# Non-local attention block with 1x1 convolutions, batch norm and residual

A Trainium2 kernel in raw Bass, and a series of changes to it. Each change is traced through the code, then its result is given.

The kernel streams images through tiles of 128 query rows, eight tiles per image, and Tensor, Scalar, Vector and Pool each run a software-pipelined `step` of their own, at fixed lags from one another. Tensor projects theta, phi and g, scores each tile into `ps_scores`, transposes the scaled probabilities through `ps_flip`, sums them against `g_parts` in `ps_y` and applies the output convolution in `ps_misc`. Scalar does the exponentials and the copies out of PSUM, Vector the row maxima, the low halves and the residual sums, Pool the scaling of probabilities and the high/low splits, and Sync most of the loads, the restacks and the stores. Operands are kept as high and low parts to preserve precision. Counting semaphores order all engines, and the expected counts are worked out from the tile, half and image indices.

## The inputs

The reference program's inputs, by name, type and shape:

~~~text
x: float32 [8, 128, 32, 32]
L0_conv_w_g: float32 [64, 128]
L0_conv_b_g: float32 [64]
L0_conv_w_theta: float32 [64, 128]
L0_conv_b_theta: float32 [64]
L0_conv_w_phi: float32 [64, 128]
L0_conv_b_phi: float32 [64]
L0_conv_w_out: float32 [128, 64]
L0_conv_b_out: float32 [128]
L0_conv_bn_gamma: float32 [128]
L0_conv_bn_beta: float32 [128]
L0_conv_bn_mean: float32 [128]
L0_conv_bn_var: float32 [128]
~~~

## The kernel

This version passes the check below.

~~~python
def build_nonlocal_attention(nc, x, w_tp_t, w_g_t, w_out_t, channel_vectors, out):
    from contextlib import ExitStack
    import concourse.bass as bass
    from concourse import mybir
    F32 = mybir.dt.float32
    F32R = mybir.dt.float32r
    F16 = mybir.dt.float16
    ALU = mybir.AluOpType
    ACT = mybir.ActivationFunctionType
    AX = mybir.AxisListType
    B, C, H, W = x.shape
    N = H * W
    CI = w_g_t.shape[1]
    P = 128
    BANK = 512
    EPS = 1e-5
    PROB_SCALE = 2.0 ** 15
    G_TOP = 2.0 ** 14
    G_LEAST = 1e-30
    MT = N // P
    TILES = B * MT
    HALF_TILES = BANK // P
    HALVES = TILES // HALF_TILES
    PER_IMAGE = N // BANK
    STEPS = 2 * MT
    LAG = 4
    FIRST_G_LATER = 3
    STACKS = 6
    PROB_RING = 4
    WARM_UP = 10
    LAST_PIECES = (slice(0, BANK - P), slice(BANK - P, BANK))
    FIRST_ORDER = ((0, 0), (1, 0), (1, 1), (0, 1))
    assert (C, CI, MT, PER_IMAGE, HALF_TILES) == (P, P // 2, 8, 2, 4) and B % 2 == 0
    x_v = x.rearrange("b c h w -> c b (h w)")
    out_v = out.rearrange("b c h w -> c b (h w)")
    with ExitStack() as ctx:
        def sbuf(name, shape, dt):
            return ctx.enter_context(nc.sbuf_tensor(name, shape, dt))
        def psum(name, shape, dt=F32):
            return ctx.enter_context(nc.psum_tensor(name, shape, dt))
        def sem(name):
            return ctx.enter_context(nc.semaphore(name))
        w_tp = sbuf("w_tp", [P, 4 * CI], F32)
        wg = sbuf("wg", [P, CI], F32)
        w_tp_hi = sbuf("w_tp_hi", [P, P], F32R)
        w_tp_lo = sbuf("w_tp_lo", [P, P], F32R)
        wout = sbuf("wout", [P, C + 1], F32)
        vec = sbuf("vec", [P, 8], F32)
        ident = sbuf("ident", [P, P], F32)
        warm = sbuf("warm", [P, P], F32)
        table_probe = sbuf("table_probe", [P, 1], F32)
        bn = sbuf("bn", [P, 8], F32)
        BIAS_TP, BIAS_TT, BIAS_PP, B_OUT, GAMMA, BETA, MEAN, VAR = (vec[:, i:i + 1] for i in range(8))
        VAR_EPS, STD, RSTD, INV, MEAN_INV, BETA_SHIFT, BIAS_SUM, SHIFT = (bn[:, i:i + 1] for i in range(8))
        x_in = [sbuf(f"x_in{i}", [P, N], F32) for i in range(2)]
        x_hi = sbuf("x_hi", [P, N], F32R)
        x_lo = sbuf("x_lo", [P, N], F32R)
        qk = sbuf("qk", [P, N], F32)
        hi = sbuf("hi", [P, N], F32R)
        lo = sbuf("lo", [P, N], F32R)
        theta_hl = [sbuf(f"theta_hl{i}", [P, N], F32R) for i in range(2)]
        phi_hh = [sbuf(f"phi_hh{i}", [P, N], F32R) for i in range(2)]
        phi_ll = [sbuf(f"phi_ll{i}", [P, N], F32R) for i in range(2)]
        g_channels = sbuf("g_channels", [P, BANK], F32)
        g_raw = sbuf("g_raw", [P, MT, CI], F32)
        g_scaled = sbuf("g_scaled", [P, MT, CI], F32)
        g_parts = [sbuf(f"g_parts{i}", [P, MT, 2 * CI], F16) for i in range(2)]
        g_peak = sbuf("g_peak", [P, 2], F32)
        g_peak_all = sbuf("g_peak_all", [P, 2], F32)
        g_unit = sbuf("g_unit", [P, 2], F32)
        g_factor = sbuf("g_factor", [P, 2], F32)
        y_unit = sbuf("y_unit", [P, 2], F32)
        resid = [sbuf(f"resid{i}", [P, N], F32) for i in range(2)]
        probs = [sbuf(f"probs{i}", [P, N], F32) for i in range(PROB_RING)]
        neg_max = sbuf("neg_max", [P, STEPS], F32)
        row_sum = sbuf("row_sum", [P, STEPS], F32)
        inv_sum = sbuf("inv_sum", [P, STEPS], F32)
        pt_hi = [sbuf(f"pt_hi{i}", [P, MT, BANK], F16) for i in range(2)]
        pt_lo = [sbuf(f"pt_lo{i}", [P, MT, BANK], F16) for i in range(2)]
        y_norm = sbuf("y_norm", [P, BANK], F32)
        ps_scores = [psum(f"ps_scores{i}", [P, N]) for i in range(2)]
        ps_flip = [psum(f"ps_flip{i}", [P, BANK]) for i in range(2)]
        ps_y = psum("ps_y", [P, BANK])
        ps_misc = psum("ps_misc", [P, BANK])
        w_tp_in = sem("w_tp_in")
        w_g_in = sem("w_g_in")
        w_out_in = sem("w_out_in")
        vectors_in = sem("vectors_in")
        x_arrived = [[sem(f"x_arrived{i}{c}") for c in range(PER_IMAGE)] for i in range(2)]
        stacked = [sem(f"stacked{i}") for i in range(2)]
        stored = [sem(f"stored{i}") for i in range(2)]
        ident_zero = sem("ident_zero")
        ident_ready = sem("ident_ready")
        warm_ready = sem("warm_ready")
        bn_step = sem("bn_step")
        bn_std = sem("bn_std")
        g_bias_ready = sem("g_bias_ready")
        shift_ready = sem("shift_ready")
        first_proj = sem("first_proj")
        first_hi = sem("first_hi")
        first_lo = sem("first_lo")
        w_hi_ready = sem("w_hi_ready")
        w_lo_ready = sem("w_lo_ready")
        x_hi_ready = sem("x_hi_ready")
        x_lo_ready = sem("x_lo_ready")
        proj_ready = sem("proj_ready")
        proj_out = sem("proj_out")
        hi_ready = sem("hi_ready")
        lo_ready = sem("lo_ready")
        g_ready = sem("g_ready")
        g_channels_out = sem("g_channels_out")
        g_flipped = sem("g_flipped")
        g_out = sem("g_out")
        g_peak_ready = sem("g_peak_ready")
        g_peak_everywhere = sem("g_peak_everywhere")
        g_unit_ready = sem("g_unit_ready")
        g_factor_ready = sem("g_factor_ready")
        g_hi_ready = sem("g_hi_ready")
        g_scaled_ready = sem("g_scaled_ready")
        g_split = sem("g_split")
        resid_ready = sem("resid_ready")
        scores_ready = sem("scores_ready")
        max_ready = sem("max_ready")
        probs_ready = sem("probs_ready")
        flipped = sem("flipped")
        pt_hi_ready = sem("pt_hi_ready")
        pt_lo_ready = sem("pt_lo_ready")
        y_ready = sem("y_ready")
        inv_sum_ready = sem("inv_sum_ready")
        probs_scaled = sem("probs_scaled")
        y_unit_ready = sem("y_unit_ready")
        y_scaled = sem("y_scaled")
        conv_ready = sem("conv_ready")
        result_ready = sem("result_ready")
        block = ctx.enter_context(nc.Block())
        def tile_at(it, k):
            return it * STEPS + k
        def half_at(it, k):
            return it * (STEPS // HALF_TILES) + k // HALF_TILES
        def image_at(it, k):
            return it * (STEPS // MT) + k // MT
        def exists(index, count):
            return not isinstance(index, int) or 0 <= index < count
        def wait(eng, semaphore, value):
            if not isinstance(value, int) or value > 0:
                eng.wait_ge(semaphore, value)
        def tile_is(it, k, t):
            return isinstance(it, int) and tile_at(it, k) == t
        def is_first(image):
            return isinstance(image, int) and image == 0
        def g_step(image, j):
            return j + FIRST_G_LATER if is_first(image) else j
        def run_steps(eng, step, head=MT):
            turns = (TILES - head - MT) // STEPS
            for k in range(head):
                step(0, k)
            with eng.Fori(0, turns) as it:
                for k in range(head, head + STEPS):
                    step(it, k)
            for k in range(head, TILES - turns * STEPS + LAG):
                step(turns, k)
        @block.sync
        def _(sp):
            def load_x(b, r):
                for c in range(PER_IMAGE):
                    cols = slice(c * BANK, (c + 1) * BANK)
                    src = x_v[:, b, cols] if isinstance(b, int) else x_v[:, bass.ds(b, 1), cols]
                    sp.dma_start(x_in[r][:, cols], src).then_inc(x_arrived[r][c], 16)
            load_x(0, 0)
            sp.dma_start(wg[:, :], w_g_t).then_inc(w_g_in, 16)
            sp.dma_start(wout[0:CI, :], w_out_t).then_inc(w_out_in, 16)
            sp.dma_start(wout[CI:P, :], w_out_t).then_inc(w_out_in, 16)
            load_x(1, 1)
            def store(it, k):
                h = half_at(it, k)
                if not exists(h, HALVES):
                    return
                part = (k // HALF_TILES) % PER_IMAGE
                ring = (k // MT) % 2
                sp.wait_ge(result_ready, h + 1)
                cols = slice(part * BANK, (part + 1) * BANK)
                dst = out_v[:, image_at(it, k), cols] if isinstance(h, int) else \
                    out_v[:, bass.ds(image_at(it, k), 1), cols]
                sp.dma_start(dst, resid[ring][:, cols]).then_inc(stored[ring], 16)
            def restack(target, to, source, start, r):
                sp.dma_start(target[to:to + CI, :].bitcast(F32),
                             source[start:start + CI, :].bitcast(F32)).then_inc(stacked[r], 16)
            def image(it, k):
                b, r = image_at(it, k), (k // MT) % 2
                store(it, k - 2 * MT + HALF_TILES)
                if exists(b + 2, B):
                    sp.wait_ge(g_ready, b + 1)
                    sp.wait_ge(resid_ready, b + 1)
                    load_x(b + 2, r)
                if exists(b + 1, B):
                    sp.wait_ge(hi_ready, b + 1)
                    restack(theta_hl[1 - r], 0, hi, 0, 1 - r)
                    restack(phi_hh[1 - r], 0, hi, CI, 1 - r)
                    restack(phi_hh[1 - r], CI, hi, CI, 1 - r)
                store(it, k - MT)
                if exists(b + 1, B):
                    sp.wait_ge(lo_ready, 2 * b + 2)
                    restack(theta_hl[1 - r], CI, lo, 0, 1 - r)
                    restack(phi_ll[1 - r], 0, lo, CI, 1 - r)
                    restack(phi_ll[1 - r], CI, lo, CI, 1 - r)
            image(0, 0)
            image(0, MT)
            with sp.Fori(1, B // 2 - 1) as it:
                image(it, 0)
                image(it, MT)
            image(B // 2 - 1, 0)
            image(B // 2 - 1, MT)
            store(B // 2, -2 * MT + HALF_TILES)
            store(B // 2, -MT)
            for n, piece in enumerate(LAST_PIECES):
                sp.wait_ge(result_ready, HALVES + n)
                cols = slice(N - BANK + piece.start, N - BANK + piece.stop)
                sp.dma_start(out_v[:, B - 1, cols], resid[1][:, cols]).then_inc(stored[1], 16)
            sp.wait_ge(stored[0], 16 * HALVES // 2)
            sp.wait_ge(stored[1], 16 * (HALVES // 2 + 1))
        @block.gpsimd
        def _(pool):
            nc.gpsimd.memset(ident[:, :], 0.0).then_inc(ident_zero, 1)
            pool.wait_ge(ident_zero, 1)
            nc.gpsimd.affine_select(out=ident[:, :], in_=ident[:, :], compare_op=ALU.not_equal, fill=1.0,
                                    base=0, pattern=[[-1, P]], channel_multiplier=1).then_inc(ident_ready, 1)
            level = pool.alloc_register("level")
            def hold(semaphore, value):
                if not isinstance(value, int):
                    pool.reg_mov(level, value)
                    pool.wait_ge(ident_ready, 1)
                    pool.wait_ge(semaphore, level)
                elif value > 0:
                    pool.wait_ge(semaphore, value)
            def step(it, k):
                b, j, r = image_at(it, k), k % MT, k // MT % 2
                t = tile_at(it, k - 1)
                if exists(t, TILES):
                    p = probs[(k - 1) % PROB_RING]
                    at = (k - 1) % STEPS
                    hold(inv_sum_ready, t + 1)
                    nc.gpsimd.tensor_scalar(out=p[:, :], in0=p[:, :], scalar1=inv_sum[:, at:at + 1],
                                            scalar2=1.0, op0=ALU.mult, op1=ALU.mult).then_inc(probs_scaled, 1)
                if tile_is(it, k, 1):
                    spread_peak(0, 0)
                if j == g_step(b, 0) and exists(b, B):
                    hold(g_factor_ready, b + 1)
                    nc.gpsimd.tensor_scalar(out=g_parts[r][:, :, 0:CI], in0=g_raw[:, :, :],
                                            scalar1=g_factor[:, r:r + 1], scalar2=1.0,
                                            op0=ALU.mult, op1=ALU.mult).then_inc(g_hi_ready, 1)
                    nc.gpsimd.tensor_scalar(out=g_scaled[:, :, :], in0=g_raw[:, :, :],
                                            scalar1=g_factor[:, r:r + 1], scalar2=1.0,
                                            op0=ALU.mult, op1=ALU.mult).then_inc(g_scaled_ready, 1)
                if j == g_step(b, 1) and exists(b, B):
                    hold(g_hi_ready, b + 1)
                    hold(g_scaled_ready, b + 1)
                    nc.gpsimd.tensor_tensor(g_parts[r][:, :, CI:2 * CI], g_scaled[:, :, :],
                                            g_parts[r][:, :, 0:CI], ALU.subtract).then_inc(g_split, 1)
                if j == 2 and exists(b + 1, B):
                    hold(proj_out, 2 * b + 2)
                    if exists(b - 1, B) or not isinstance(b, int):
                        hold(stacked[r], it * 16 * STACKS + 16 * STACKS * ((k // MT + 1) // 2))
                    nc.gpsimd.tensor_scalar(out=hi[:, :], in0=qk[:, :], scalar1=1.0, scalar2=0.0,
                                            op0=ALU.mult, op1=ALU.add).then_inc(hi_ready, 1)
                if j in (3, 4) and exists(b + 1, B):
                    cols = slice((j - 3) * BANK, (j - 2) * BANK)
                    hold(hi_ready, b + 1)
                    nc.gpsimd.tensor_tensor(lo[:, cols], qk[:, cols], hi[:, cols].bitcast(F32),
                                            ALU.subtract).then_inc(lo_ready, 1)
                if j == 5 and exists(b + 2, B):
                    hold(g_ready, b + 2)
                    split_x(it * 16 + 16 * (k // STEPS + 2), r, 0)
                if j in (6, 7) and exists(b + 2, B):
                    split_x(b + 2, r, j - 5)
                if j == 1 and exists(b, B):
                    hold(shift_ready, 1)
                    for c in range(PER_IMAGE):
                        hold(x_arrived[r][c], it * 16 + 16 * (k // STEPS + 1))
                    hold(stored[r], it * 16 * PER_IMAGE + 16 * PER_IMAGE * (k // STEPS))
                    nc.gpsimd.tensor_scalar(out=resid[r][:, :], in0=x_in[r][:, :], scalar1=SHIFT, scalar2=1.0,
                                            op0=ALU.add, op1=ALU.mult).then_inc(resid_ready, 1)
                if j == 7 and exists(b + 1, B):
                    spread_peak(b + 1, 1 - r)
            def split_x(count, r, part):
                if part == 0:
                    for c in range(PER_IMAGE):
                        hold(x_arrived[r][c], count)
                    nc.gpsimd.tensor_scalar(out=x_hi[:, :], in0=x_in[r][:, :], scalar1=1.0, scalar2=0.0,
                                            op0=ALU.mult, op1=ALU.add).then_inc(x_hi_ready, 1)
                else:
                    cols = slice((part - 1) * BANK, part * BANK)
                    hold(x_hi_ready, count)
                    nc.gpsimd.tensor_tensor(x_lo[:, cols], x_in[r][:, cols], x_hi[:, cols].bitcast(F32),
                                            ALU.subtract).then_inc(x_lo_ready, 1)
            def spread_peak(b, r):
                hold(g_peak_ready, b + 1)
                nc.gpsimd.partition_all_reduce(g_peak_all[:, r:r + 1], g_peak[:, r:r + 1], P,
                                               bass.bass_isa.ReduceOp.max).then_inc(g_peak_everywhere, 1)
            theta_phi = w_tp[:, CI:3 * CI]
            pool.wait_ge(w_tp_in, 16)
            nc.gpsimd.tensor_scalar(out=w_tp_hi[:, :], in0=theta_phi, scalar1=1.0, scalar2=0.0,
                                    op0=ALU.mult, op1=ALU.add).then_inc(w_hi_ready, 1)
            pool.wait_ge(w_hi_ready, 1)
            nc.gpsimd.tensor_tensor(w_tp_lo[:, :], theta_phi, w_tp_hi[:, :].bitcast(F32),
                                    ALU.subtract).then_inc(w_lo_ready, 1)
            split_x(16, 1, 0)
            split_x(1, 1, 1)
            split_x(1, 1, 2)
            run_steps(pool, step, head=STEPS)
        @block.scalar
        def _(act):
            def evacuate_g(b, source, target):
                wait(act, g_split, b)
                nc.scalar.activation(target, source, ACT.Copy).then_inc(g_out, 1)
            def scale_y(h, r, source, cols):
                act.wait_ge(y_ready, h + 1)
                nc.scalar.activation(y_norm[:, cols], source, ACT.Copy,
                                     scale=y_unit[:, r:r + 1]).then_inc(y_scaled, 1)
            act.dma_start(w_tp[:, :], w_tp_t).then_inc(w_tp_in, 16)
            act.dma_start(vec[:, :], channel_vectors).then_inc(vectors_in, 16)
            act.wait_ge(bn_step, 1)
            nc.scalar.activation(STD, VAR_EPS, ACT.Sqrt).then_inc(bn_std, 1)
            act.wait_ge(bn_std, 1)
            nc.scalar.activation(table_probe[:, :], STD, ACT.Exp)
            for n, (is_phi, c) in enumerate(FIRST_ORDER):
                cols = slice(c * BANK, (c + 1) * BANK)
                target, bias = ((theta_hl[0], BIAS_TT), (phi_hh[0], BIAS_PP))[is_phi]
                act.wait_ge(first_proj, n + 1)
                nc.scalar.activation(target[:, cols], ps_scores[1 - is_phi][:, cols], ACT.Identity,
                                     bias=bias).then_inc(first_hi, 1)
            act.wait_ge(g_ready, 1)
            evacuate_g(0, ps_flip[0][:, :], g_raw[:, :, :].rearrange("p t c -> p (t c)"))
            def step(it, k):
                image, j = image_at(it, k), k % MT
                if j in (1, 2) and exists(image + 1, B):
                    c = j - 1
                    act.wait_ge(proj_ready, 2 * image + c + 1)
                    wait(act, lo_ready, 2 * image)
                    nc.scalar.activation(qk[:, c * BANK:(c + 1) * BANK], ps_misc[:, :], ACT.Identity,
                                         bias=BIAS_TP).then_inc(proj_out, 1)
                h = half_at(it, k - 10)
                if j % HALF_TILES == 2 and exists(h, HALVES - 2):
                    act.wait_ge(y_unit_ready, image_at(it, k - 10) + 1)
                    scale_y(h, (k - 10) // MT % 2, ps_y[:, :], slice(0, BANK))
                if tile_is(it, k, TILES + 1):
                    scale_y(HALVES - 2, 1, ps_y[:, :], slice(0, BANK))
                if j == 4 and exists(image + 1, B):
                    act.wait_ge(g_ready, image + 2)
                    nc.scalar.activation(g_channels[:, :], ps_misc[:, :], ACT.Copy).then_inc(g_channels_out, 1)
                if j == 5 and exists(image + 1, B):
                    act.wait_ge(g_flipped, image + 1)
                    evacuate_g(image + 1, ps_misc[:, :].rearrange("p (a c i) -> p a c i", c=PER_IMAGE, i=CI),
                               g_raw[:, :, :].rearrange("p (c a) i -> p a c i", c=PER_IMAGE))
                t = tile_at(it, k - 2)
                if exists(t, TILES):
                    slot, ring = (k - 2) % HALF_TILES, (k - 2) // HALF_TILES % 2
                    if slot == 0:
                        wait(act, y_ready, half_at(it, k - 2) - 1)
                    for c in range(2):
                        act.wait_ge(flipped, 2 * t + c + 1)
                        nc.scalar.activation(
                            pt_hi[ring][:, c * HALF_TILES:(c + 1) * HALF_TILES, slot * P:(slot + 1) * P],
                            ps_flip[c][:, :].rearrange("p (a n) -> p a n", n=P),
                            ACT.Copy, scale=PROB_SCALE).then_inc(pt_hi_ready, 1)
                t = tile_at(it, k)
                if exists(t, TILES):
                    act.wait_ge(max_ready, t + 1)
                    wait(act, flipped, 2 * (t - PROB_RING) + 2)
                    nc.scalar.activation(probs[k % PROB_RING][:, :], ps_scores[k % 2][:, :], ACT.Exp,
                                         bias=neg_max[:, k % STEPS:k % STEPS + 1],
                                         accum_out=row_sum[:, k % STEPS:k % STEPS + 1]).then_inc(probs_ready, 1)
            run_steps(act, step)
            act.wait_ge(conv_ready, HALVES - 1)
            scale_y(HALVES - 1, 1, ps_y[:, LAST_PIECES[0]], LAST_PIECES[0])
            scale_y(HALVES, 1, ps_scores[0][:, 0:P], LAST_PIECES[1])
        @block.vector
        def _(dve):
            nc.vector.memset(warm[:, :], 0.0).then_inc(warm_ready, 1)
            dve.wait_ge(vectors_in, 16)
            nc.vector.tensor_scalar(out=VAR_EPS, in0=VAR, scalar1=EPS, scalar2=None,
                                    op0=ALU.add).then_inc(bn_step, 1)
            dve.wait_ge(bn_std, 1)
            nc.vector.reciprocal(RSTD, STD).then_inc(bn_step, 1)
            dve.wait_ge(bn_step, 2)
            nc.vector.tensor_tensor(INV, GAMMA, RSTD, ALU.mult).then_inc(bn_step, 1)
            dve.wait_ge(bn_step, 3)
            nc.vector.tensor_tensor(MEAN_INV, MEAN, INV, ALU.mult).then_inc(bn_step, 1)
            dve.wait_ge(bn_step, 4)
            nc.vector.tensor_tensor(BETA_SHIFT, BETA, MEAN_INV, ALU.subtract).then_inc(bn_step, 1)
            for n, (is_phi, c) in enumerate(FIRST_ORDER):
                cols = slice(c * BANK, (c + 1) * BANK)
                high, target, bias, rows = ((theta_hl[0], theta_hl[0], BIAS_TT, slice(CI, P)),
                                            (phi_hh[0], phi_ll[0], BIAS_PP, slice(0, P)))[is_phi]
                dve.wait_ge(first_hi, n + 1)
                nc.vector.scalar_tensor_tensor(out=target[rows, cols], in0=ps_scores[1 - is_phi][rows, cols],
                                               scalar=bias[rows, :], in1=high[rows, cols].bitcast(F32),
                                               op0=ALU.add, op1=ALU.subtract).then_inc(first_lo, 1)
            def peak_of_g(b, r):
                dve.wait_ge(g_out, b + 1)
                wait(dve, g_peak_everywhere, b - 1)
                nc.vector.tensor_reduce(out=g_peak[:, r:r + 1], in_=g_raw[:, :, :], op=ALU.max, axis=AX.XY,
                                        apply_absolute_value=True).then_inc(g_peak_ready, 1)
            def row_maximum(t, k):
                dve.wait_ge(scores_ready, t + 1)
                nc.vector.tensor_reduce(out=neg_max[:, k % STEPS:k % STEPS + 1], in_=ps_scores[k % 2][:, :],
                                        op=ALU.max, axis=AX.X, negate=True).then_inc(max_ready, 1)
            def add_residual(h, target, source):
                dve.wait_ge(conv_ready, h + 1)
                nc.vector.scalar_tensor_tensor(out=target, in0=source, scalar=INV, in1=target,
                                               op0=ALU.mult, op1=ALU.add).then_inc(result_ready, 1)
            row_maximum(0, 0)
            dve.wait_ge(g_bias_ready, 1)
            nc.vector.tensor_tensor(BIAS_SUM, ps_flip[1][:, 0:1], B_OUT, ALU.add).then_inc(bn_step, 1)
            dve.wait_ge(bn_step, 6)
            nc.vector.scalar_tensor_tensor(out=SHIFT, in0=BIAS_SUM, scalar=INV, in1=BETA_SHIFT,
                                           op0=ALU.mult, op1=ALU.add).then_inc(shift_ready, 1)
            def step(it, k):
                image, j = image_at(it, k), k % MT
                t = tile_at(it, k - 1)
                if exists(t, TILES):
                    at = (k - 1) % STEPS
                    dve.wait_ge(probs_ready, t + 1)
                    nc.vector.reciprocal(inv_sum[:, at:at + 1], row_sum[:, at:at + 1]).then_inc(inv_sum_ready, 1)
                h = half_at(it, k - 11)
                if j % HALF_TILES == 3 and exists(h, HALVES - 2):
                    ring, part = (k - 11) // MT % 2, (k - 11) // HALF_TILES % PER_IMAGE
                    dve.wait_ge(resid_ready, image_at(it, k - 11) + 1)
                    add_residual(h, resid[ring][:, part * BANK:(part + 1) * BANK], ps_misc[:, :])
                if tile_is(it, k, 1):
                    peak_of_g(0, 0)
                if j == 6 and exists(image + 1, B):
                    peak_of_g(image + 1, (k // MT + 1) % 2)
                if j == (2 if is_first(image) else 0) and exists(image, B):
                    r = k // MT % 2
                    dve.wait_ge(g_peak_everywhere, image + 1)
                    nc.vector.tensor_scalar(out=g_unit[:, r:r + 1], in0=g_peak_all[:, r:r + 1],
                                            scalar1=G_LEAST, scalar2=1.0 / G_TOP,
                                            op0=ALU.max, op1=ALU.mult).then_inc(g_unit_ready, 1)
                    dve.wait_ge(g_unit_ready, image + 1)
                    nc.vector.reciprocal(g_factor[:, r:r + 1], g_unit[:, r:r + 1]).then_inc(g_factor_ready, 1)
                    nc.vector.tensor_scalar(out=y_unit[:, r:r + 1], in0=g_unit[:, r:r + 1],
                                            scalar1=1.0 / PROB_SCALE, scalar2=None,
                                            op0=ALU.mult).then_inc(y_unit_ready, 1)
                t = tile_at(it, k - 2)
                if exists(t, TILES):
                    slot, ring = (k - 2) % HALF_TILES, (k - 2) // HALF_TILES % 2
                    for c in range(2):
                        where = (slice(None), slice(c * HALF_TILES, (c + 1) * HALF_TILES),
                                 slice(slot * P, (slot + 1) * P))
                        dve.wait_ge(pt_hi_ready, 2 * t + c + 1)
                        nc.vector.scalar_tensor_tensor(
                            out=pt_lo[ring][where], in0=ps_flip[c][:, :].rearrange("p (a n) -> p a n", n=P),
                            scalar=PROB_SCALE, in1=pt_hi[ring][where],
                            op0=ALU.mult, op1=ALU.subtract).then_inc(pt_lo_ready, 1)
                t = tile_at(it, k + 1)
                if exists(t, TILES):
                    row_maximum(t, k + 1)
            run_steps(dve, step)
            dve.wait_ge(resid_ready, B)
            add_residual(HALVES - 2, resid[1][:, 0:BANK], ps_misc[:, :])
            add_residual(HALVES - 1, resid[1][:, BANK:N - P], ps_scores[1][:, 0:BANK - P])
            add_residual(HALVES, resid[1][:, N - P:N], ps_scores[0][:, BANK:BANK + P])
        @block.tensor
        def _(pe):
            def project(weights, c, r, arrived, target, done):
                pe.wait_ge(x_arrived[r][c], arrived)
                nc.tensor.matmul(target, weights, x_in[r][:, c * BANK:(c + 1) * BANK],
                                 start=True, stop=True).then_inc(done, 1)
            def first_g(tiles):
                for m in tiles:
                    last = nc.tensor.matmul(ps_flip[0][:, m * CI:(m + 1) * CI], x_in[0][:, m * P:(m + 1) * P],
                                            wg[:, :], start=True, stop=True)
                return last
            def scores(t, it, k):
                r, cols = k // MT % 2, slice(k % MT * P, (k % MT + 1) * P)
                if k % MT == 0 and not (isinstance(t, int) and t == 0):
                    pe.wait_ge(stacked[r], it * 16 * STACKS + 16 * STACKS * ((k // MT + 1) // 2))
                if isinstance(t, int) and t < 2:
                    pe.wait_ge(first_lo, (len(FIRST_ORDER) - 1, len(FIRST_ORDER))[t])
                wait(pe, probs_ready, t - 1)
                for n, phi in enumerate((phi_hh[r], phi_ll[r])):
                    for c in range(PER_IMAGE):
                        cc = slice(c * BANK, (c + 1) * BANK)
                        last = nc.tensor.matmul(ps_scores[k % 2][:, cc], theta_hl[r][:, cols], phi[:, cc],
                                                start=(n == 0), stop=(n == 1))
                last.then_inc(scores_ready, 1)
            def weighted_sum(quarters, ring, r, target, to, cols):
                g = g_parts[r]
                for quarter in quarters:
                    for m in (2 * quarter, 2 * quarter + 1):
                        nc.tensor.matmul(target[:, to], g[:, m, :], pt_hi[ring][:, m, cols],
                                         start=(m == 0), stop=False, skip_group_check=True)
                    for side in range(2):
                        m = 2 * quarter + side
                        last = nc.tensor.matmul(target[side * CI:(side + 1) * CI, to], g[:, m, 0:CI],
                                                pt_lo[ring][:, m, cols], start=False, stop=(m >= MT - 2),
                                                skip_group_check=True)
                if quarters[-1] == HALF_TILES - 1:
                    last.then_inc(y_ready, 1)
            def convolve(h, target, cols):
                pe.wait_ge(y_scaled, h + 1)
                nc.tensor.matmul(target, wout[:, 0:C], y_norm[:, cols],
                                 start=True, stop=True).then_inc(conv_ready, 1)
            pe.wait_ge(warm_ready, 1)
            for _ in range(WARM_UP):
                nc.tensor.matmul(ps_y[:, 0:P], warm[:, :], warm[:, :], start=True, stop=True)
            pe.wait_ge(w_tp_in, 16)
            for is_phi, c in FIRST_ORDER:
                project(w_tp[:, 2 * CI * is_phi:2 * CI * (is_phi + 1)], c, 0, 16,
                        ps_scores[1 - is_phi][:, c * BANK:(c + 1) * BANK], first_proj)
            pe.wait_ge(w_g_in, 16)
            first_g(range(MT // 2))
            scores(0, 0, 0)
            first_g(range(MT // 2, MT)).then_inc(g_ready, 1)
            pe.wait_ge(w_out_in, 32)
            nc.tensor.matmul(ps_flip[1][:, 0:1], wout[0:CI, 0:C], wout[0:CI, C:C + 1],
                             start=True, stop=True).then_inc(g_bias_ready, 1)
            pe.wait_ge(ident_ready, 1)
            def step(it, k):
                image, j = image_at(it, k), k % MT
                t = tile_at(it, k - 2)
                if exists(t, TILES):
                    pe.wait_ge(probs_scaled, t + 1)
                    for c in range(2):
                        if isinstance(t, int) and t == 0:
                            pe.wait_ge(*((g_out, 1), (shift_ready, 1))[c])
                        wait(pe, pt_lo_ready, 2 * t + c - 1)
                        for a in range(HALF_TILES):
                            m = c * HALF_TILES + a
                            last = nc.tensor.transpose(ps_flip[c][:, a * P:(a + 1) * P],
                                                       probs[(k - 2) % PROB_RING][:, m * P:(m + 1) * P],
                                                       ident[:, :])
                        last.then_inc(flipped, 1)
                t = tile_at(it, k + 1)
                if exists(t, TILES):
                    scores(t, it, k + 1)
                h, quarter = half_at(it, k - 6), (k - 6) % HALF_TILES
                if exists(h, HALVES - 2):
                    if quarter == 0:
                        pe.wait_ge(pt_lo_ready, 2 * HALF_TILES * h + 2 * HALF_TILES)
                        pe.wait_ge(g_split, image_at(it, k - 6) + 1)
                        wait(pe, y_scaled, h)
                    weighted_sum((quarter,), (k - 6) // HALF_TILES % 2, (k - 6) // MT % 2,
                                 ps_y, slice(0, BANK), slice(0, BANK))
                if tile_is(it, k, TILES - 2):
                    pe.wait_ge(pt_lo_ready, 2 * (TILES - HALF_TILES))
                    pe.wait_ge(g_split, B)
                    pe.wait_ge(y_scaled, HALVES - 2)
                for tile, quarters in ((TILES - 2, (0,)), (TILES - 1, (1, 2)), (TILES, (3,))):
                    if tile_is(it, k, tile):
                        weighted_sum(quarters, 0, 1, ps_y, slice(0, BANK), slice(0, BANK))
                more = exists(image + 1, B)
                if j in (0, 1) and more:
                    if j == 0:
                        if isinstance(image, int) and image == 0:
                            pe.wait_ge(w_lo_ready, 1)
                        pe.wait_ge(x_lo_ready, 2 * image + 2)
                    else:
                        pe.wait_ge(proj_out, 2 * image + 1)
                    cols = slice(j * BANK, (j + 1) * BANK)
                    for n, (w, xs) in enumerate(((w_tp_hi, x_hi), (w_tp_lo, x_hi), (w_tp_hi, x_lo))):
                        last = nc.tensor.matmul(ps_misc[:, :], w[:, :], xs[:, cols],
                                                start=(n == 0), stop=(n == 2))
                    last.then_inc(proj_ready, 1)
                h = half_at(it, k - 10)
                if j % HALF_TILES == 2 and exists(h, HALVES - 2):
                    if more:
                        pe.wait_ge(*((proj_out, 2 * image + 2) if j == 2 else (g_out, image + 2)))
                    else:
                        wait(pe, result_ready, h)
                    convolve(h, ps_misc[:, :], slice(0, BANK))
                if j == 3 and more:
                    wait(pe, proj_out, 2 * image + 2)
                    wait(pe, result_ready, 2 * image - 1)
                    for c in range(PER_IMAGE):
                        last = nc.tensor.matmul(ps_misc[c * CI:(c + 1) * CI, :], wg[:, :],
                                                x_in[(k // MT + 1) % 2][:, c * BANK:(c + 1) * BANK],
                                                start=True, stop=True, skip_group_check=True)
                    last.then_inc(g_ready, 1)
                if j == 4 and more:
                    pe.wait_ge(g_channels_out, image + 1)
                    for a in range(HALF_TILES):
                        last = nc.tensor.transpose(ps_misc[:, a * P:(a + 1) * P],
                                                   g_channels[:, a * P:(a + 1) * P], ident[:, :])
                    last.then_inc(g_flipped, 1)
            run_steps(pe, step)
            whole = tuple(range(HALF_TILES))
            pe.wait_ge(result_ready, HALVES - 2)
            convolve(HALVES - 2, ps_misc[:, :], slice(0, BANK))
            pe.wait_ge(pt_lo_ready, 2 * TILES - 2)
            weighted_sum(whole, 1, 1, ps_y, LAST_PIECES[0], LAST_PIECES[0])
            pe.wait_ge(pt_lo_ready, 2 * TILES)
            pe.wait_ge(probs_ready, TILES)
            weighted_sum(whole, 1, 1, ps_scores[0], slice(0, P), LAST_PIECES[1])
            convolve(HALVES - 1, ps_scores[1][:, 0:BANK - P], LAST_PIECES[0])
            convolve(HALVES, ps_scores[0][:, BANK:BANK + P], LAST_PIECES[1])
def kernel(x, L0_conv_w_g, L0_conv_b_g, L0_conv_w_theta, L0_conv_b_theta, L0_conv_w_phi, L0_conv_b_phi,
           L0_conv_w_out, L0_conv_b_out, L0_conv_bn_gamma, L0_conv_bn_beta, L0_conv_bn_mean, L0_conv_bn_var):
    import concourse.bacc as bacc
    import numpy as np
    from concourse import mybir
    from concourse.bass_utils import run_bass_kernel_spmd
    def rows(*parts):
        return np.ascontiguousarray(np.stack([np.asarray(p) for p in parts], axis=1))
    theta, phi = np.asarray(L0_conv_w_theta), np.asarray(L0_conv_w_phi)
    w_tp_t = np.ascontiguousarray(np.concatenate([theta, theta, phi, phi]).T)
    w_g_t = np.ascontiguousarray(np.asarray(L0_conv_w_g).T)
    w_out_t = np.ascontiguousarray(np.concatenate([np.asarray(L0_conv_w_out).T,
                                                   np.asarray(L0_conv_b_g)[:, None]], axis=1))
    b_theta, b_phi = np.asarray(L0_conv_b_theta), np.asarray(L0_conv_b_phi)
    vectors = rows(np.concatenate([b_theta, b_phi]), np.concatenate([b_theta, b_theta]),
                   np.concatenate([b_phi, b_phi]), L0_conv_b_out, L0_conv_bn_gamma,
                   L0_conv_bn_beta, L0_conv_bn_mean, L0_conv_bn_var)
    arrays = {"x_in_dram": np.ascontiguousarray(x), "w_tp_t_dram": w_tp_t, "w_g_t_dram": w_g_t,
              "w_out_t_dram": w_out_t, "vectors_dram": vectors}
    nc = bacc.Bacc("TRN2", target_bir_lowering=False, num_devices=1)
    args = [nc.dram_tensor(name, a.shape, mybir.dt.from_np(a.dtype), kind="ExternalInput").ap()
            for name, a in arrays.items()]
    shape = arrays["x_in_dram"].shape
    out = nc.dram_tensor("out_dram", shape, mybir.dt.float32, kind="ExternalOutput").ap()
    build_nonlocal_attention(nc, *args, out)
    return run_bass_kernel_spmd(nc, [arrays], core_ids=[0]).results[0]["out_dram"]
~~~

## The check

Each version is built for the chip and then run in the instruction-level simulator with its race detector on. The run must end, and the outputs must be finite and agree with the reference within bounds. A version can fail by a data race (a PSUM bank conflict among them), a semaphore race, a deadlock, NaN or inf, wrong values, a read of memory that it has not written, or a refusal by the build. The simulator fills memory that was never written with NaN and refuses most reads of bytes that still belong to an earlier tile.

## Change 1, to the kernel above

~~~diff
--- before.py
+++ after.py
@@ -24,10 +24,9 @@
     PER_IMAGE = N // BANK
     STEPS = 2 * MT
     LAG = 4
-    FIRST_G_LATER = 3
     STACKS = 6
     PROB_RING = 4
-    WARM_UP = 10
+    WARM_UP = 6
     LAST_PIECES = (slice(0, BANK - P), slice(BANK - P, BANK))
     FIRST_ORDER = ((0, 0), (1, 0), (1, 1), (0, 1))
     assert (C, CI, MT, PER_IMAGE, HALF_TILES) == (P, P // 2, 8, 2, 4) and B % 2 == 0
@@ -148,8 +147,6 @@
             return isinstance(it, int) and tile_at(it, k) == t
         def is_first(image):
             return isinstance(image, int) and image == 0
-        def g_step(image, j):
-            return j + FIRST_G_LATER if is_first(image) else j
         def run_steps(eng, step, head=MT):
             turns = (TILES - head - MT) // STEPS
             for k in range(head):
@@ -243,7 +240,7 @@
                                             scalar2=1.0, op0=ALU.mult, op1=ALU.mult).then_inc(probs_scaled, 1)
                 if tile_is(it, k, 1):
                     spread_peak(0, 0)
-                if j == g_step(b, 0) and exists(b, B):
+                if j == 0 and exists(b, B) and not is_first(b):
                     hold(g_factor_ready, b + 1)
                     nc.gpsimd.tensor_scalar(out=g_parts[r][:, :, 0:CI], in0=g_raw[:, :, :],
                                             scalar1=g_factor[:, r:r + 1], scalar2=1.0,
@@ -251,9 +248,9 @@
                     nc.gpsimd.tensor_scalar(out=g_scaled[:, :, :], in0=g_raw[:, :, :],
                                             scalar1=g_factor[:, r:r + 1], scalar2=1.0,
                                             op0=ALU.mult, op1=ALU.mult).then_inc(g_scaled_ready, 1)
-                if j == g_step(b, 1) and exists(b, B):
+                if j == 1 and exists(b, B) and not is_first(b):
                     hold(g_hi_ready, b + 1)
-                    hold(g_scaled_ready, b + 1)
+                    hold(g_scaled_ready, b)
                     nc.gpsimd.tensor_tensor(g_parts[r][:, :, CI:2 * CI], g_scaled[:, :, :],
                                             g_parts[r][:, :, 0:CI], ALU.subtract).then_inc(g_split, 1)
                 if j == 2 and exists(b + 1, B):
@@ -441,6 +438,16 @@
                     nc.vector.tensor_scalar(out=y_unit[:, r:r + 1], in0=g_unit[:, r:r + 1],
                                             scalar1=1.0 / PROB_SCALE, scalar2=None,
                                             op0=ALU.mult).then_inc(y_unit_ready, 1)
+                if tile_is(it, k, 2):
+                    dve.wait_ge(g_factor_ready, 1)
+                    nc.vector.tensor_scalar(out=g_parts[0][:, :, 0:CI], in0=g_raw[:, :, :],
+                                            scalar1=g_factor[:, 0:1], scalar2=None,
+                                            op0=ALU.mult).then_inc(g_hi_ready, 1)
+                if tile_is(it, k, 3):
+                    dve.wait_ge(g_hi_ready, 1)
+                    nc.vector.scalar_tensor_tensor(out=g_parts[0][:, :, CI:2 * CI], in0=g_raw[:, :, :],
+                                                   scalar=g_factor[:, 0:1], in1=g_parts[0][:, :, 0:CI],
+                                                   op0=ALU.mult, op1=ALU.subtract).then_inc(g_split, 1)
                 t = tile_at(it, k - 2)
                 if exists(t, TILES):
                     slot, ring = (k - 2) % HALF_TILES, (k - 2) // HALF_TILES % 2
@@ -534,21 +541,7 @@
                 t = tile_at(it, k + 1)
                 if exists(t, TILES):
                     scores(t, it, k + 1)
-                h, quarter = half_at(it, k - 6), (k - 6) % HALF_TILES
-                if exists(h, HALVES - 2):
-                    if quarter == 0:
-                        pe.wait_ge(pt_lo_ready, 2 * HALF_TILES * h + 2 * HALF_TILES)
-                        pe.wait_ge(g_split, image_at(it, k - 6) + 1)
-                        wait(pe, y_scaled, h)
-                    weighted_sum((quarter,), (k - 6) // HALF_TILES % 2, (k - 6) // MT % 2,
-                                 ps_y, slice(0, BANK), slice(0, BANK))
-                if tile_is(it, k, TILES - 2):
-                    pe.wait_ge(pt_lo_ready, 2 * (TILES - HALF_TILES))
-                    pe.wait_ge(g_split, B)
-                    pe.wait_ge(y_scaled, HALVES - 2)
-                for tile, quarters in ((TILES - 2, (0,)), (TILES - 1, (1, 2)), (TILES, (3,))):
-                    if tile_is(it, k, tile):
-                        weighted_sum(quarters, 0, 1, ps_y, slice(0, BANK), slice(0, BANK))
+                image, j = image_at(it, k), k % MT
                 more = exists(image + 1, B)
                 if j in (0, 1) and more:
                     if j == 0:
@@ -583,6 +576,21 @@
                         last = nc.tensor.transpose(ps_misc[:, a * P:(a + 1) * P],
                                                    g_channels[:, a * P:(a + 1) * P], ident[:, :])
                     last.then_inc(g_flipped, 1)
+                h, quarter = half_at(it, k - 6), (k - 6) % HALF_TILES
+                if exists(h, HALVES - 2):
+                    if quarter == 0:
+                        pe.wait_ge(pt_lo_ready, 2 * HALF_TILES * h + 2 * HALF_TILES)
+                        pe.wait_ge(g_split, image_at(it, k - 6) + 1)
+                        wait(pe, y_scaled, h)
+                    weighted_sum((quarter,), (k - 6) // HALF_TILES % 2, (k - 6) // MT % 2,
+                                 ps_y, slice(0, BANK), slice(0, BANK))
+                if tile_is(it, k, TILES - 2):
+                    pe.wait_ge(pt_lo_ready, 2 * (TILES - HALF_TILES))
+                    pe.wait_ge(g_split, B)
+                    pe.wait_ge(y_scaled, HALVES - 2)
+                for tile, quarters in ((TILES - 2, (0,)), (TILES - 1, (1, 2)), (TILES, (3,))):
+                    if tile_is(it, k, tile):
+                        weighted_sum(quarters, 0, 1, ps_y, slice(0, BANK), slice(0, BANK))
             run_steps(pe, step)
             whole = tuple(range(HALF_TILES))
             pe.wait_ge(result_ready, HALVES - 2)
~~~

Image 0's split into `g_parts[0]` moves from Pool to Vector, the `weighted_sum` calls move to the end of the Tensor step, and `WARM_UP` becomes 6. Two things are to be checked: whether every wait in the reordered Tensor step is met by work that does not itself wait on that step's later `weighted_sum`, and whether `g_hi_ready`, `g_scaled_ready` and `g_split` match their waits for every image.

Up to half `HALVES - 3`, half h is summed in Tensor's steps 4h + 6 to 4h + 9, and its last quarter raises `y_ready`. Scalar asks for that count only in step 4h + 10, in `scale_y` and at `slot == 0`. Half `HALVES - 2` ends in Tensor's step `TILES`, one step ahead of its `scale_y`. Ahead of the sum Tensor now waits for `x_lo_ready`, `proj_out`, `y_scaled`, `g_channels_out`, `g_out` and `result_ready`. The Pool splits, Scalar copies and Vector's `add_residual` behind these use Tensor work of earlier steps, and `convolve` in step 4h + 10 needs, of the sums, none later than half h's finished one. No wait reaches into its own step's sum.

`g_hi_ready` and `g_split` each rise once for image 0, in Vector's steps 2 and 3, and once per later image on Pool. That gives b + 1 after image b, as `hold(g_hi_ready, b + 1)` and `pe.wait_ge(g_split, image_at(it, k - 6) + 1)` ask. Pool alone raises `g_scaled_ready`, for images 1 to b, so `hold(g_scaled_ready, b)` asks for all of them. Pool first writes `g_parts[0]` for image 2, after `g_factor_ready` at 3, which Vector raises in step 16, past its own split.

Verdict: it passes the check.

Result: the version passed the check.

## Change 2, to the kernel above

~~~diff
--- before.py
+++ after.py
@@ -409,11 +409,6 @@
                 nc.vector.scalar_tensor_tensor(out=target, in0=source, scalar=INV, in1=target,
                                                op0=ALU.mult, op1=ALU.add).then_inc(result_ready, 1)
             row_maximum(0, 0)
-            dve.wait_ge(g_bias_ready, 1)
-            nc.vector.tensor_tensor(BIAS_SUM, ps_flip[1][:, 0:1], B_OUT, ALU.add).then_inc(bn_step, 1)
-            dve.wait_ge(bn_step, 6)
-            nc.vector.scalar_tensor_tensor(out=SHIFT, in0=BIAS_SUM, scalar=INV, in1=BETA_SHIFT,
-                                           op0=ALU.mult, op1=ALU.add).then_inc(shift_ready, 1)
             def step(it, k):
                 image, j = image_at(it, k), k % MT
                 t = tile_at(it, k - 1)
@@ -427,6 +422,11 @@
                     dve.wait_ge(resid_ready, image_at(it, k - 11) + 1)
                     add_residual(h, resid[ring][:, part * BANK:(part + 1) * BANK], ps_misc[:, :])
                 if tile_is(it, k, 1):
+                    dve.wait_ge(g_bias_ready, 1)
+                    nc.vector.tensor_tensor(BIAS_SUM, ps_flip[1][:, 0:1], B_OUT, ALU.add).then_inc(bn_step, 1)
+                    dve.wait_ge(bn_step, 6)
+                    nc.vector.scalar_tensor_tensor(out=SHIFT, in0=BIAS_SUM, scalar=INV, in1=BETA_SHIFT,
+                                                   op0=ALU.mult, op1=ALU.add).then_inc(shift_ready, 1)
                     peak_of_g(0, 0)
                 if j == 6 and exists(image + 1, B):
                     peak_of_g(image + 1, (k // MT + 1) % 2)
~~~

The Vector instructions that compute `BIAS_SUM` and `SHIFT` move from before the steps into step 1, ahead of `peak_of_g(0, 0)`. Two things are to be checked: whether `ps_flip[1][:, 0:1]` is read before any transpose overwrites it, and whether all that Vector waits for up to `shift_ready` can finish without an engine that is itself waiting on `shift_ready`.

Tensor's bias matmul writes `ps_flip[1][:, 0:1]` and raises `g_bias_ready` before its steps. The next writers of that bank are tile 0's transposes with c = 1, in Tensor's step 2, behind `pe.wait_ge(*((g_out, 1), (shift_ready, 1))[c])`. `SHIFT` raises `shift_ready` after `dve.wait_ge(bn_step, 6)`: the batch-norm lines give five counts and `BIAS_SUM`, the reader of `ps_flip[1]`, the sixth. The read is therefore complete before any transpose into that bank.

Up to `shift_ready` Vector waits for `scores_ready` at 2 in step 0, then for `probs_ready` at 1 and `g_bias_ready` at 1 in step 1. Tensor scores tile 1 in step 0, and before its steps needs only loads, Vector's opening `warm_ready`, `first_lo` and Pool's early `ident_ready`. Scalar's `ACT.Exp` for tile 0 needs `g_ready` and `max_ready` at 1, the latter from `row_maximum(0, 0)` ahead of the steps. `shift_ready` is awaited by Tensor in step 2 and by Pool in step 1 at `hold(shift_ready, 1)`. Vector needs nothing that lies behind either wait.

Verdict: it passes the check.

Result: the version passed the check.

## Change 3, on top of change 1

~~~diff
--- before.py
+++ after.py
@@ -28,7 +28,7 @@
     PROB_RING = 4
     WARM_UP = 6
     LAST_PIECES = (slice(0, BANK - P), slice(BANK - P, BANK))
-    FIRST_ORDER = ((0, 0), (1, 0), (1, 1), (0, 1))
+    NEEDED_BY_TILE_0 = 3
     assert (C, CI, MT, PER_IMAGE, HALF_TILES) == (P, P // 2, 8, 2, 4) and B % 2 == 0
     x_v = x.rearrange("b c h w -> c b (h w)")
     out_v = out.rearrange("b c h w -> c b (h w)")
@@ -81,6 +81,10 @@
         ps_flip = [psum(f"ps_flip{i}", [P, BANK]) for i in range(2)]
         ps_y = psum("ps_y", [P, BANK])
         ps_misc = psum("ps_misc", [P, BANK])
+        first_order = ((0, slice(0, P), ps_misc[:, 0:P]), (1, slice(0, BANK), ps_scores[0][:, 0:BANK]),
+                       (1, slice(BANK, N), ps_scores[0][:, BANK:N]),
+                       (0, slice(P, BANK), ps_scores[1][:, P:BANK]),
+                       (0, slice(BANK, N), ps_scores[1][:, BANK:N]))
         w_tp_in = sem("w_tp_in")
         w_g_in = sem("w_g_in")
         w_out_in = sem("w_out_in")
@@ -319,11 +323,10 @@
             nc.scalar.activation(STD, VAR_EPS, ACT.Sqrt).then_inc(bn_std, 1)
             act.wait_ge(bn_std, 1)
             nc.scalar.activation(table_probe[:, :], STD, ACT.Exp)
-            for n, (is_phi, c) in enumerate(FIRST_ORDER):
-                cols = slice(c * BANK, (c + 1) * BANK)
+            for n, (is_phi, cols, projected) in enumerate(first_order):
                 target, bias = ((theta_hl[0], BIAS_TT), (phi_hh[0], BIAS_PP))[is_phi]
                 act.wait_ge(first_proj, n + 1)
-                nc.scalar.activation(target[:, cols], ps_scores[1 - is_phi][:, cols], ACT.Identity,
+                nc.scalar.activation(target[:, cols], projected, ACT.Identity,
                                      bias=bias).then_inc(first_hi, 1)
             act.wait_ge(g_ready, 1)
             evacuate_g(0, ps_flip[0][:, :], g_raw[:, :, :].rearrange("p t c -> p (t c)"))
@@ -384,12 +387,11 @@
             nc.vector.tensor_tensor(MEAN_INV, MEAN, INV, ALU.mult).then_inc(bn_step, 1)
             dve.wait_ge(bn_step, 4)
             nc.vector.tensor_tensor(BETA_SHIFT, BETA, MEAN_INV, ALU.subtract).then_inc(bn_step, 1)
-            for n, (is_phi, c) in enumerate(FIRST_ORDER):
-                cols = slice(c * BANK, (c + 1) * BANK)
+            for n, (is_phi, cols, projected) in enumerate(first_order):
                 high, target, bias, rows = ((theta_hl[0], theta_hl[0], BIAS_TT, slice(CI, P)),
                                             (phi_hh[0], phi_ll[0], BIAS_PP, slice(0, P)))[is_phi]
                 dve.wait_ge(first_hi, n + 1)
-                nc.vector.scalar_tensor_tensor(out=target[rows, cols], in0=ps_scores[1 - is_phi][rows, cols],
+                nc.vector.scalar_tensor_tensor(out=target[rows, cols], in0=projected[rows, :],
                                                scalar=bias[rows, :], in1=high[rows, cols].bitcast(F32),
                                                op0=ALU.add, op1=ALU.subtract).then_inc(first_lo, 1)
             def peak_of_g(b, r):
@@ -483,7 +485,7 @@
                 if k % MT == 0 and not (isinstance(t, int) and t == 0):
                     pe.wait_ge(stacked[r], it * 16 * STACKS + 16 * STACKS * ((k // MT + 1) // 2))
                 if isinstance(t, int) and t < 2:
-                    pe.wait_ge(first_lo, (len(FIRST_ORDER) - 1, len(FIRST_ORDER))[t])
+                    pe.wait_ge(first_lo, (NEEDED_BY_TILE_0, len(first_order))[t])
                 wait(pe, probs_ready, t - 1)
                 for n, phi in enumerate((phi_hh[r], phi_ll[r])):
                     for c in range(PER_IMAGE):
@@ -512,9 +514,10 @@
             for _ in range(WARM_UP):
                 nc.tensor.matmul(ps_y[:, 0:P], warm[:, :], warm[:, :], start=True, stop=True)
             pe.wait_ge(w_tp_in, 16)
-            for is_phi, c in FIRST_ORDER:
-                project(w_tp[:, 2 * CI * is_phi:2 * CI * (is_phi + 1)], c, 0, 16,
-                        ps_scores[1 - is_phi][:, c * BANK:(c + 1) * BANK], first_proj)
+            for is_phi, cols, projected in first_order:
+                pe.wait_ge(x_arrived[0][cols.start // BANK], 16)
+                nc.tensor.matmul(projected, w_tp[:, 2 * CI * is_phi:2 * CI * (is_phi + 1)],
+                                 x_in[0][:, cols], start=True, stop=True).then_inc(first_proj, 1)
             pe.wait_ge(w_g_in, 16)
             first_g(range(MT // 2))
             scores(0, 0, 0)
~~~

The first theta projection is cut into three column pieces, the first of which goes to `ps_misc`, and tile 0 waits for three pieces. Two things are to be checked: whether `first_lo` at `NEEDED_BY_TILE_0` covers all that `scores(0, 0, 0)` reads and overwrites, and whether both readers of `ps_misc[:, 0:P]` finish before step 0 projects the next image into `ps_misc`.

`first_order` runs theta columns 0 to 127, phi 0 to 511, phi 512 to 1023, then the two remaining theta pieces. `scores(0, 0, 0)` reads columns 0 to 127 of `theta_hl[0]` and all of `phi_hh[0]` and `phi_ll[0]`, and overwrites both banks of `ps_scores[0]`. Those are pieces 0, 1 and 2. Vector's queue is a strict FIFO (the Trainium skill, PSUM — Partial Sum Buffer), so `first_lo` at 3 stands for these three. Each followed `dve.wait_ge(first_hi, n + 1)`, so Scalar is done with them too.

`ps_misc[:, 0:P]` holds piece 0, read by Scalar and then by Vector. Tensor's next write of that bank is step 0's projection, behind tile 0's wait for 3 and tile 1's wait for all five, so both reads are over. The five pieces lie in five banks, so no projection shares a bank with a read of another piece. `projected[rows, :]` spans exactly the columns its matmul wrote, so no unwritten PSUM is read.

Verdict: it passes the check.

Result: the version passed the check.

## Change 4, to the kernel above

~~~diff
--- before.py
+++ after.py
@@ -251,9 +251,9 @@
                     nc.gpsimd.tensor_scalar(out=g_scaled[:, :, :], in0=g_raw[:, :, :],
                                             scalar1=g_factor[:, r:r + 1], scalar2=1.0,
                                             op0=ALU.mult, op1=ALU.mult).then_inc(g_scaled_ready, 1)
-                if j == g_step(b, 1) and exists(b, B):
+                if j == 1 and exists(b, B) and not is_first(b):
                     hold(g_hi_ready, b + 1)
-                    hold(g_scaled_ready, b + 1)
+                    hold(g_scaled_ready, b)
                     nc.gpsimd.tensor_tensor(g_parts[r][:, :, CI:2 * CI], g_scaled[:, :, :],
                                             g_parts[r][:, :, 0:CI], ALU.subtract).then_inc(g_split, 1)
                 if j == 2 and exists(b + 1, B):
~~~

Pool's subtraction into `g_parts[r][:, :, CI:2 * CI]` now runs at `j == 1` for every image but the first, and holds for `g_scaled_ready` at `b`. Two things are to be checked: whether `g_split` reaches the counts that `weighted_sum` and `evacuate_g` wait for, and whether `g_scaled_ready` at `b` guarantees that image `b`'s `g_scaled` is complete before it is read.

Image 0 still multiplies in Pool's step 3, but `not is_first(b)` bars its subtraction, the only line that raises `g_split`. The first subtraction is image 1's, in step 9, so the count after image b is b, one short of `image_at(it, k - 6) + 1`. Scalar meets the gap first: `evacuate_g` for image 1, in step 5, waits for `g_split` at 1. Pool's step 9 lies behind its step 6, which holds for tile 5's `inv_sum_ready` from Vector's step 6. Vector is still in step 5, waiting for tile 3 on `pt_hi_ready`, which stands at 6 after tiles 0 to 2. Tile 3's copy follows `evacuate_g` in Scalar's step 5, and the circle closes. Tensor's step 6 waits for tile 3's `pt_lo`.

`g_scaled_ready` is 1 after image 0 and b + 1 after image b. For image 1, `hold(g_scaled_ready, b)` is met by image 0's count alone, so it does not cover image 1's `g_scaled`. That second fault sits in step 9, which Pool never reaches.

Verdict: it deadlocks.

Result: the version deadlocked.

~~~text
DeadlockException: Deadlock detected!
simulate(): machine quiescent with 56 timeline(s) still parked — deadlock:
  core 0 I-1188: parked on SemWait { wait: SyncWait { sync_type: semaphore, id: 146, ant_name: Some("pt_hi_ready"), wait_mode: sem_ge_imm, wait_value: Some(7), wait_reg: None }, receive_overhead_ns: 7 }
  core 0 I-1190: parked on DeviceAcquire { device: Engine { engine: DVE, component: WAIT_STAGE }, role: OTHER, parts: DeviceParts { mask: 65535, mode: 0 } }
  core 0 I-1192: parked on DeviceAcquire { device: Engine { engine: DVE, component: WAIT_STAGE }, role: OTHER, parts: DeviceParts { mask: 65535, mode: 0 } }
  core 0 I-1194: parked on DeviceAcquire { device: Engine { engine: DVE, component: WAIT_STAGE }, role: OTHER, parts: DeviceParts { mask: 65535, mode: 0 } }
[cut]
~~~

## Change 5, on top of change 1

~~~diff
--- before.py
+++ after.py
@@ -28,7 +28,9 @@
     PROB_RING = 4
     WARM_UP = 6
     LAST_PIECES = (slice(0, BANK - P), slice(BANK - P, BANK))
-    FIRST_ORDER = ((0, 0), (1, 0), (1, 1), (0, 1))
+    FIRST_ORDER = ((0, slice(0, P)), (1, slice(0, BANK)), (1, slice(BANK, N)),
+                   (0, slice(P, BANK)), (0, slice(BANK, N)))
+    NEEDED_BY_TILE_0 = 3
     assert (C, CI, MT, PER_IMAGE, HALF_TILES) == (P, P // 2, 8, 2, 4) and B % 2 == 0
     x_v = x.rearrange("b c h w -> c b (h w)")
     out_v = out.rearrange("b c h w -> c b (h w)")
@@ -319,8 +321,7 @@
             nc.scalar.activation(STD, VAR_EPS, ACT.Sqrt).then_inc(bn_std, 1)
             act.wait_ge(bn_std, 1)
             nc.scalar.activation(table_probe[:, :], STD, ACT.Exp)
-            for n, (is_phi, c) in enumerate(FIRST_ORDER):
-                cols = slice(c * BANK, (c + 1) * BANK)
+            for n, (is_phi, cols) in enumerate(FIRST_ORDER):
                 target, bias = ((theta_hl[0], BIAS_TT), (phi_hh[0], BIAS_PP))[is_phi]
                 act.wait_ge(first_proj, n + 1)
                 nc.scalar.activation(target[:, cols], ps_scores[1 - is_phi][:, cols], ACT.Identity,
@@ -384,8 +385,7 @@
             nc.vector.tensor_tensor(MEAN_INV, MEAN, INV, ALU.mult).then_inc(bn_step, 1)
             dve.wait_ge(bn_step, 4)
             nc.vector.tensor_tensor(BETA_SHIFT, BETA, MEAN_INV, ALU.subtract).then_inc(bn_step, 1)
-            for n, (is_phi, c) in enumerate(FIRST_ORDER):
-                cols = slice(c * BANK, (c + 1) * BANK)
+            for n, (is_phi, cols) in enumerate(FIRST_ORDER):
                 high, target, bias, rows = ((theta_hl[0], theta_hl[0], BIAS_TT, slice(CI, P)),
                                             (phi_hh[0], phi_ll[0], BIAS_PP, slice(0, P)))[is_phi]
                 dve.wait_ge(first_hi, n + 1)
@@ -469,10 +469,6 @@
             add_residual(HALVES, resid[1][:, N - P:N], ps_scores[0][:, BANK:BANK + P])
         @block.tensor
         def _(pe):
-            def project(weights, c, r, arrived, target, done):
-                pe.wait_ge(x_arrived[r][c], arrived)
-                nc.tensor.matmul(target, weights, x_in[r][:, c * BANK:(c + 1) * BANK],
-                                 start=True, stop=True).then_inc(done, 1)
             def first_g(tiles):
                 for m in tiles:
                     last = nc.tensor.matmul(ps_flip[0][:, m * CI:(m + 1) * CI], x_in[0][:, m * P:(m + 1) * P],
@@ -483,7 +479,7 @@
                 if k % MT == 0 and not (isinstance(t, int) and t == 0):
                     pe.wait_ge(stacked[r], it * 16 * STACKS + 16 * STACKS * ((k // MT + 1) // 2))
                 if isinstance(t, int) and t < 2:
-                    pe.wait_ge(first_lo, (len(FIRST_ORDER) - 1, len(FIRST_ORDER))[t])
+                    pe.wait_ge(first_lo, (NEEDED_BY_TILE_0, len(FIRST_ORDER))[t])
                 wait(pe, probs_ready, t - 1)
                 for n, phi in enumerate((phi_hh[r], phi_ll[r])):
                     for c in range(PER_IMAGE):
@@ -512,9 +508,10 @@
             for _ in range(WARM_UP):
                 nc.tensor.matmul(ps_y[:, 0:P], warm[:, :], warm[:, :], start=True, stop=True)
             pe.wait_ge(w_tp_in, 16)
-            for is_phi, c in FIRST_ORDER:
-                project(w_tp[:, 2 * CI * is_phi:2 * CI * (is_phi + 1)], c, 0, 16,
-                        ps_scores[1 - is_phi][:, c * BANK:(c + 1) * BANK], first_proj)
+            for is_phi, cols in FIRST_ORDER:
+                pe.wait_ge(x_arrived[0][cols.start // BANK], 16)
+                nc.tensor.matmul(ps_scores[1 - is_phi][:, cols], w_tp[:, 2 * CI * is_phi:2 * CI * (is_phi + 1)],
+                                 x_in[0][:, cols], start=True, stop=True).then_inc(first_proj, 1)
             pe.wait_ge(w_g_in, 16)
             first_g(range(MT // 2))
             scores(0, 0, 0)
~~~

The first theta projection is cut into three column pieces, all kept in `ps_scores[1]`, and tile 0 waits for three of the five pieces. Two things are to be checked: whether the matmul into `ps_scores[1][:, P:BANK]` is kept apart from Scalar's and Vector's reads of `ps_scores[1][:, 0:P]` in that bank, and whether `first_lo` at `NEEDED_BY_TILE_0` covers what `scores(0, 0, 0)` reads.

Piece 0 goes to columns 0 to 127 of `ps_scores[1]` and piece 3 to columns 128 to 511. A bank holds 512 fp32 values, so both lie in the tensor's first bank, on all four quadrants. The loop's only wait is `pe.wait_ge(x_arrived[0][cols.start // BANK], 16)`, and for piece 3 the index is 0, already passed for piece 0. Scalar reads piece 0 after `first_proj` at 1, which piece 0 itself raises, while piece 3 raises the fourth count. Tensor thus runs on to piece 3 with nothing placing it before or after Scalar's read.

The Trainium skill, PSUM — Partial Sum Buffer, states that such a write and read collide even at disjoint columns and that the reader can get wrong data. Vector's read after `first_hi` at 1 is equally unguarded, but it comes after Scalar's.

`first_lo` at 3 stands for theta columns 0 to 127 and both phi halves, which is all that `scores(0, 0, 0)` reads, so that place holds. The shared bank remains unordered.

Verdict: it fails with a data race.

Result: the version failed with a data race.

~~~text
PsumBankConflict: PSUM bank conflict (core 0): Activation READ(ps_scores1) and the earlier PE WRITE(ps_scores1) both use PSUM bank 2, partitions 0-31, and nothing orders them: the earlier instruction is PE instruction #10 and engine Activation is only synchronized with PE instructions through #7. Two engines may not access one 2048-byte PSUM bank within the same 32-partition quadrant at the same time, reads included and whether or not their bytes overlap (here partitions 0-127 on PE and 0-127 on Activation): the bank is one single-ported RAM per partition and the hardware does not arbitrate. On trn2 the NEFF runs to completion and NRT reports TRAINIUM_NC_ERROR_TYPE_PSUM_COLLISION (NRT_EXEC_COMPLETED_WITH_ERR, code 1004), a colliding read can return corrupted data and a colliding Activation or DVE write is mostly dropped; measured for every pairing of a PE write, an Activation read or write and a DVE read or write in one block, clean across quadrants and across banks. Order the two with a semaphore wait, or put them on different banks. (neuron-cc's scheduler fences such pairs, in a pass concourse does not run; Tile serializes the accesses to each PSUM bank.)
[cut]
~~~

## Change 6, on top of change 3

~~~diff
--- before.py
+++ after.py
@@ -328,10 +328,11 @@
                 act.wait_ge(first_proj, n + 1)
                 nc.scalar.activation(target[:, cols], projected, ACT.Identity,
                                      bias=bias).then_inc(first_hi, 1)
-            act.wait_ge(g_ready, 1)
-            evacuate_g(0, ps_flip[0][:, :], g_raw[:, :, :].rearrange("p t c -> p (t c)"))
             def step(it, k):
                 image, j = image_at(it, k), k % MT
+                if tile_is(it, k, 1):
+                    act.wait_ge(g_ready, 1)
+                    evacuate_g(0, ps_flip[0][:, :], g_raw[:, :, :].rearrange("p t c -> p (t c)"))
                 if j in (1, 2) and exists(image + 1, B):
                     c = j - 1
                     act.wait_ge(proj_ready, 2 * image + c + 1)
@@ -408,11 +409,6 @@
                 nc.vector.scalar_tensor_tensor(out=target, in0=source, scalar=INV, in1=target,
                                                op0=ALU.mult, op1=ALU.add).then_inc(result_ready, 1)
             row_maximum(0, 0)
-            dve.wait_ge(g_bias_ready, 1)
-            nc.vector.tensor_tensor(BIAS_SUM, ps_flip[1][:, 0:1], B_OUT, ALU.add).then_inc(bn_step, 1)
-            dve.wait_ge(bn_step, 6)
-            nc.vector.scalar_tensor_tensor(out=SHIFT, in0=BIAS_SUM, scalar=INV, in1=BETA_SHIFT,
-                                           op0=ALU.mult, op1=ALU.add).then_inc(shift_ready, 1)
             def step(it, k):
                 image, j = image_at(it, k), k % MT
                 t = tile_at(it, k - 1)
@@ -426,6 +422,11 @@
                     dve.wait_ge(resid_ready, image_at(it, k - 11) + 1)
                     add_residual(h, resid[ring][:, part * BANK:(part + 1) * BANK], ps_misc[:, :])
                 if tile_is(it, k, 1):
+                    dve.wait_ge(g_bias_ready, 1)
+                    nc.vector.tensor_tensor(BIAS_SUM, ps_flip[1][:, 0:1], B_OUT, ALU.add).then_inc(bn_step, 1)
+                    dve.wait_ge(bn_step, 6)
+                    nc.vector.scalar_tensor_tensor(out=SHIFT, in0=BIAS_SUM, scalar=INV, in1=BETA_SHIFT,
+                                                   op0=ALU.mult, op1=ALU.add).then_inc(shift_ready, 1)
                     peak_of_g(0, 0)
                 if j == 6 and exists(image + 1, B):
                     peak_of_g(image + 1, (k // MT + 1) % 2)
@@ -471,10 +472,6 @@
             add_residual(HALVES, resid[1][:, N - P:N], ps_scores[0][:, BANK:BANK + P])
         @block.tensor
         def _(pe):
-            def project(weights, c, r, arrived, target, done):
-                pe.wait_ge(x_arrived[r][c], arrived)
-                nc.tensor.matmul(target, weights, x_in[r][:, c * BANK:(c + 1) * BANK],
-                                 start=True, stop=True).then_inc(done, 1)
             def first_g(tiles):
                 for m in tiles:
                     last = nc.tensor.matmul(ps_flip[0][:, m * CI:(m + 1) * CI], x_in[0][:, m * P:(m + 1) * P],
@@ -519,8 +516,9 @@
                 nc.tensor.matmul(projected, w_tp[:, 2 * CI * is_phi:2 * CI * (is_phi + 1)],
                                  x_in[0][:, cols], start=True, stop=True).then_inc(first_proj, 1)
             pe.wait_ge(w_g_in, 16)
+            scores(0, 0, 0)
             first_g(range(MT // 2))
-            scores(0, 0, 0)
+            scores(1, 0, 1)
             first_g(range(MT // 2, MT)).then_inc(g_ready, 1)
             pe.wait_ge(w_out_in, 32)
             nc.tensor.matmul(ps_flip[1][:, 0:1], wout[0:CI, 0:C], wout[0:CI, C:C + 1],
@@ -542,7 +540,7 @@
                                                        ident[:, :])
                         last.then_inc(flipped, 1)
                 t = tile_at(it, k + 1)
-                if exists(t, TILES):
+                if exists(t, TILES) and not tile_is(it, k, 0):
                     scores(t, it, k + 1)
                 image, j = image_at(it, k), k % MT
                 more = exists(image + 1, B)
~~~

Tiles 0 and 1 are scored around the first half of `first_g`, image 0's `evacuate_g` and the `SHIFT` computation move into step 1, and `project` is deleted. Two things are to be checked: whether the waits on `g_ready`, `g_out`, `shift_ready` and `max_ready` form no cycle, and whether the early `scores(1, 0, 1)` overwrites `ps_scores[1]` only after its projections are read.

`g_ready` rises after `scores(1, 0, 1)`, whose one wait is `first_lo` at 5, since `t - 1` is 0. MATMULs complete in program order (the Trainium skill, TensorE: Matmul & The Clock Gate), so that increment covers all eight matmuls of `first_g`. Scalar's step 0 needs `max_ready` at 1, from `row_maximum(0, 0)` ahead of the steps. Its step 1 needs `g_ready`, `proj_ready` at 1 from Tensor's step 0, and `max_ready` at 2 from Vector's step 0. Vector's step 1 needs `probs_ready` at 1, `g_bias_ready`, then `g_out` from Scalar's step 1 and `scores_ready` at 3 from Tensor's step 1. Tensor asks for `g_out` and `shift_ready` no earlier than step 2, so no cycle forms.

Pieces 3 and 4 lie in `ps_scores[1]`. Tile 1 takes `len(first_order)`, which is 5, so Vector has read both pieces, each after Scalar through `first_hi`. Step 0 skips tile 1 by `not tile_is(it, k, 0)`, so `scores_ready` still counts each tile once. The same wait precedes step 0's projection into `ps_misc`.

Verdict: it passes the check.

Result: the version passed the check.
